# Windowed attention: membership matrix built directly in fp32, fp32 PE transposes, and a new PSUM layout for the transposes and Vector scratch

A Trainium2 kernel in raw Bass, reviewed for correctness before it was run.

## The reference

~~~python
import numpy as np
import jax
import jax.numpy as jnp
def _softmax(x, axis=-1):
    return jax.nn.softmax(x, axis=axis)
def _gelu(x):
    return jax.nn.gelu(x, approximate=True)
def _silu(x):
    return jax.nn.silu(x)
def _sigmoid(x):
    return jax.nn.sigmoid(x)
def _layernorm(x, axis=-1, eps=1e-05):
    m = jnp.mean(x, axis=axis, keepdims=True)
    v = jnp.var(x, axis=axis, keepdims=True)
    return (x - m) / jnp.sqrt(v + eps)
def _scatter_add(tgt, idx, src, axis=0):
    return tgt.at[idx].add(src)
def _segment_sum(src, seg, n):
    return jax.ops.segment_sum(src, seg, n)
kernel_name = 'mk_gnn_ffn_d1_gnn_r8_6ff0ff'
def setup_inputs(seed: int=0):
    np.random.seed(seed)
    _w = jnp.asarray
    def _rec_inputs():
        import jax
        import jax.numpy as jnp
        _gk = jax.random.key(seed)
        x = -0.0002117 + 1 * jax.random.normal(jax.random.fold_in(_gk, 1), (6250, 512), jnp.float32)
        src = jax.random.randint(jax.random.fold_in(_gk, 2), (100000,), 0, 6250, jnp.int32)
        dst = jnp.minimum((6250 * jax.random.uniform(jax.random.fold_in(_gk, 3), (100000,)) ** 2.0).astype(jnp.int32), 49999)
        _o = jnp.argsort(dst, stable=True)
        src = src[_o]
        dst = dst[_o]
        edge_attr_8 = jax.random.uniform(jax.random.fold_in(_gk, 12), (100000, 8), jnp.float32, 0.0, 1)
        return (x, src, dst, edge_attr_8)
    x, src, dst, edge_attr_8 = _rec_inputs()
    def _L0_gnn_setup():
        import jax, jax.numpy as jnp
        import numpy as np
        N = 6250
        E = 100000
        IN_DIM = 512
        OUT_DIM = 64
        NUM_HEADS = 8
        NEG_SLOPE = 0.2
        key = jax.random.key(seed)
        ks = jax.random.split(key, 8)
        feat = jax.random.normal(ks[0], (N, IN_DIM), dtype=jnp.float32)
        dist = jax.random.uniform(ks[1], (E, NUM_HEADS), dtype=jnp.float32)
        src = jax.random.randint(ks[2], (E,), 0, N, dtype=jnp.int32)
        dst = jax.random.randint(ks[3], (E,), 0, N, dtype=jnp.int32)
        W = jax.random.normal(ks[4], (NUM_HEADS * OUT_DIM, IN_DIM), dtype=jnp.float32) / np.sqrt(IN_DIM)
        b = jax.random.normal(ks[5], (NUM_HEADS * OUT_DIM,), dtype=jnp.float32) * 0.01
        w_att_src = jax.random.normal(ks[6], (NUM_HEADS, OUT_DIM), dtype=jnp.float32)
        w_att_dst = jax.random.normal(ks[7], (NUM_HEADS, OUT_DIM), dtype=jnp.float32)
        return {'feat': feat, 'dist': dist, 'src': src, 'dst': dst, 'W': W, 'b': b, 'w_att_src': w_att_src, 'w_att_dst': w_att_dst}
    _L0_gnn_all = _L0_gnn_setup()
    _L0_gnn_in = {k: v for k, v in _L0_gnn_all.items() if k in ('W', 'b', 'w_att_src', 'w_att_dst')}
    del _L0_gnn_all
    def _L0_ffn_setup():
        import jax, jax.numpy as jnp
        import numpy as np
        MARK_AX, OP_ADD, OP_SUB = (0, 1, 2)
        ALU_LO, ALU_HI = (16, 32)
        AX_CARRY_LO, AX_CARRY_HI = (48, 64)
        OPCODE_BASE = 80
        OUTPUT_LO, OUTPUT_HI, CARRY = (128, 144, 160)
        NIB_A, NIB_B, OP_START = (0, 1, 10)
        RESULT, CARRY_OUT = (100, 101)
        GE_POS, GE_DIM = (8, 160)
        OPC_ADD, OPC_SUB = (25, 26)
        B, S, D = (8, 512, 512)
        def _decode_nibble(x, base):
            return jnp.argmax(x[..., base:base + 16] > 0.5, axis=-1).astype(x.dtype)
        def _pipeline(h, W, b):
            for i in range(3):
                h = jnp.einsum('bspd,od->bspo', h, W[i]) + b[i]
                if i < 2:
                    h = jax.nn.relu(h)
            return h
        key = jax.random.key(seed)
        kx, k1, k2, k3, k4 = jax.random.split(key, 5)
        x_bd = jax.random.uniform(kx, (B, S, D), dtype=jnp.float32)
        Wa = jax.random.normal(k1, (3, GE_DIM, GE_DIM), dtype=jnp.float32) * 0.05
        ba = jax.random.normal(k2, (3, GE_DIM), dtype=jnp.float32) * 0.05
        Ws = jax.random.normal(k3, (3, GE_DIM, GE_DIM), dtype=jnp.float32) * 0.05
        bs = jax.random.normal(k4, (3, GE_DIM), dtype=jnp.float32) * 0.05
        return {'x_bd': x_bd, 'Wa': Wa, 'ba': ba, 'Ws': Ws, 'bs': bs}
    _L0_ffn_all = _L0_ffn_setup()
    _L0_ffn_in = {k: v for k, v in _L0_ffn_all.items() if k in ('Wa', 'ba', 'Ws', 'bs')}
    del _L0_ffn_all
    return {'x': x, 'src': src, 'dst': dst, 'edge_attr_8': edge_attr_8, 'L0_gnn_W': _L0_gnn_in['W'], 'L0_gnn_b': _L0_gnn_in['b'], 'L0_gnn_w_att_src': _L0_gnn_in['w_att_src'], 'L0_gnn_w_att_dst': _L0_gnn_in['w_att_dst'], 'L0_ffn_Wa': _L0_ffn_in['Wa'], 'L0_ffn_ba': _L0_ffn_in['ba'], 'L0_ffn_Ws': _L0_ffn_in['Ws'], 'L0_ffn_bs': _L0_ffn_in['bs']}
def reference(x, src, dst, edge_attr_8, L0_gnn_W, L0_gnn_b, L0_gnn_w_att_src, L0_gnn_w_att_dst, L0_ffn_Wa, L0_ffn_ba, L0_ffn_Ws, L0_ffn_bs):
    import jax
    import jax.numpy as jnp
    def _L0_gnn_ref(feat, dist, src, dst, W, b, w_att_src, w_att_dst):
        import jax, jax.numpy as jnp
        import numpy as np
        N = 6250
        E = 100000
        IN_DIM = 512
        OUT_DIM = 64
        NUM_HEADS = 8
        NEG_SLOPE = 0.2
        h = jax.nn.leaky_relu(feat @ W.T + b, negative_slope=NEG_SLOPE)
        h = h.reshape(N, NUM_HEADS, OUT_DIM)
        e_src = jnp.sum(h * w_att_src, axis=-1)
        e_dst = jnp.sum(h * w_att_dst, axis=-1)
        e = jax.nn.leaky_relu(e_src[src] + e_dst[dst], negative_slope=NEG_SLOPE)
        m = jax.ops.segment_max(e, dst, num_segments=N)
        ex = jnp.exp(e - m[dst])
        s = jax.ops.segment_sum(ex, dst, num_segments=N)
        a = ex / s[dst] * dist
        msg = h[src] * a[:, :, None]
        out = jax.ops.segment_sum(msg, dst, num_segments=N)
        return out.reshape(N, NUM_HEADS * OUT_DIM)
    def _L0_ffn_ref(x_bd, Wa, ba, Ws, bs):
        import jax, jax.numpy as jnp
        import numpy as np
        MARK_AX, OP_ADD, OP_SUB = (0, 1, 2)
        ALU_LO, ALU_HI = (16, 32)
        AX_CARRY_LO, AX_CARRY_HI = (48, 64)
        OPCODE_BASE = 80
        OUTPUT_LO, OUTPUT_HI, CARRY = (128, 144, 160)
        NIB_A, NIB_B, OP_START = (0, 1, 10)
        RESULT, CARRY_OUT = (100, 101)
        GE_POS, GE_DIM = (8, 160)
        OPC_ADD, OPC_SUB = (25, 26)
        B, S, D = (8, 512, 512)
        def _decode_nibble(x, base):
            return jnp.argmax(x[..., base:base + 16] > 0.5, axis=-1).astype(x.dtype)
        def _pipeline(h, W, b):
            for i in range(3):
                h = jnp.einsum('bspd,od->bspo', h, W[i]) + b[i]
                if i < 2:
                    h = jax.nn.relu(h)
            return h
        x = x_bd
        Bsz, seq, _ = x.shape
        x_ge = jnp.zeros((Bsz, seq, GE_POS, GE_DIM), dtype=x.dtype)
        x_ge = x_ge.at[..., 0, NIB_A].set(_decode_nibble(x, ALU_LO))
        x_ge = x_ge.at[..., 1, NIB_A].set(_decode_nibble(x, ALU_HI))
        x_ge = x_ge.at[..., 0, NIB_B].set(_decode_nibble(x, AX_CARRY_LO))
        x_ge = x_ge.at[..., 1, NIB_B].set(_decode_nibble(x, AX_CARRY_HI))
        x_ge = x_ge.at[..., :, OP_START + OPC_ADD].set(x[..., OPCODE_BASE + OPC_ADD][..., None])
        x_ge = x_ge.at[..., :, OP_START + OPC_SUB].set(x[..., OPCODE_BASE + OPC_SUB][..., None])
        mark = x[..., MARK_AX] > 0.5
        m_add = mark & (x[..., OP_ADD] > 0.5)
        m_sub = mark & ~(x[..., OP_ADD] > 0.5) & (x[..., OP_SUB] > 0.5)
        active = (m_add | m_sub).astype(x.dtype)
        y_add = _pipeline(x_ge, Wa, ba)
        y_sub = _pipeline(x_ge, Ws, bs)
        y = jnp.where(m_add[..., None, None], y_add, jnp.where(m_sub[..., None, None], y_sub, x_ge))
        res_lo = jnp.clip(jnp.round(y[..., 0, RESULT]), 0, 15).astype(jnp.int32)
        res_hi = jnp.clip(jnp.round(y[..., 1, RESULT]), 0, 15).astype(jnp.int32)
        oh_lo = jax.nn.one_hot(res_lo, 16, dtype=x.dtype) * active[..., None]
        oh_hi = jax.nn.one_hot(res_hi, 16, dtype=x.dtype) * active[..., None]
        carry = (jnp.round(y[..., 1, CARRY_OUT]) > 0.5).astype(x.dtype) * active
        out = x
        out = out.at[..., OUTPUT_LO:OUTPUT_LO + 16].add(2.0 * oh_lo)
        out = out.at[..., OUTPUT_HI:OUTPUT_HI + 16].add(2.0 * oh_hi)
        out = out.at[..., CARRY].add(carry)
        return out
    x = x + _L0_gnn_ref(_layernorm(x, axis=-1), edge_attr_8, src, dst, L0_gnn_W, L0_gnn_b, L0_gnn_w_att_src, L0_gnn_w_att_dst)
    x = x + _L0_ffn_ref(_layernorm(x, axis=-1)[None], L0_ffn_Wa, L0_ffn_ba, L0_ffn_Ws, L0_ffn_bs)[0]
    return x
_drawn_inputs = setup_inputs
def setup_inputs(seed=0):
    import zlib
    import numpy as np
    out = dict(_drawn_inputs(seed))
    spreads = {}
    factors = {'L0_gnn_b': 8.0}
    for name, (base, spread) in spreads.items():
        noise = np.random.default_rng([zlib.crc32(name.encode()), seed]).standard_normal(out[name].shape)
        drawn = base * np.exp(spread * noise) if base else spread * noise
        out[name] = jnp.asarray(drawn.astype(out[name].dtype))
    for name, factor in factors.items():
        out[name] = (out[name] * factor).astype(out[name].dtype)
    return out
~~~

## The kernel before

This version passed the check below.

Parts that the change does not touch are left out, as marked.

~~~python
from contextlib import ExitStack
import concourse.bass as bass
import numpy as np
from concourse import mybir
F32 = mybir.dt.float32
I32 = mybir.dt.int32
BF16 = mybir.dt.bfloat16
ALU = mybir.AluOpType
ACT = mybir.ActivationFunctionType
AX = mybir.AxisListType.X
P = 128
N, D, HEADS, E = 6250, 512, 8, 100000
HD = D // HEADS
SLOPE = 0.2
EPS = 1e-5
NODE_TILES = -(-N // P)
NODES = NODE_TILES * P
ROWS = NODES + P
NOWHERE = NODES
DC = D // P
HALF = D // 2 + HEADS // 2
ROW = 2 * HALF
GROUP = 7
CARRY_ROW = 32
GROUP_EDGES = P * GROUP - 1
GROUPS = -(-E // GROUP_EDGES)
EDGE_TILES = GROUPS * GROUP
TINY = 1e-30
FAR = 1 << 20
LOWEST = -3e38
SAFE_WIDTH = 64.0
RMAX = bass.bass_isa.ReduceOp.max
GE = 160
REM = GE - P
RESULT, CARRY_OUT = 100, 101
NIB_A, NIB_B, OP_ADD_IN, OP_SUB_IN = 0, 1, 35, 36
X_OP_ADD, X_OP_SUB = 105, 106
OPS_AT = 16
PAIRS = OPS_AT + 18
COMBOS = [(0, 0), (0, 1), (1, 0), (1, 1)]
OUTS = 6
CHUNK = 4
CHUNKS = NODE_TILES // CHUNK
# ... lines 44 to 63 left out
def reused(turn, slots=2):
    return not (isinstance(turn, int) and turn < slots)
def dma_count(turn, slot, slots=2):
    if isinstance(turn, int):
        return 16 * ((turn - slot) // slots + 1)
# ... lines 69 to 86 left out
def project(nc, top, banks, t, keep):
    with ExitStack() as ctx:
        def sb(name, shape, dt=F32):
            return ctx.enter_context(nc.sbuf_tensor(name, shape, dt))
        def sem(name):
            return top.enter_context(nc.semaphore(name))
# ... lines 93 to 131 left out
        CONSTS = 6 * 16
        last = NODE_TILES - 1
        with nc.Block() as block:
            @block.sync
            def _(sp):
# ... lines 137 to 144 left out
                load(1, 1)
                sp.dma_start(keep["ident"][:, :], t["ident"]).then_inc(s_const, 16)
                sp.dma_start(wt[:, :, :], t["wt"].rearrange("(c p) n -> p c n", p=P)).then_inc(s_const, 16)
                sp.dma_start(bias3[:, :], t["bias3"]).then_inc(s_const, 16)
# ... lines 149 to 261 left out
            @block.scalar
            def _(act):
                def leaky(n, s):
                    act.wait_ge(s_h, n + 1)
                    if reused(n):
                        act.wait_ge(s_row, n - 1)
                    nc.scalar.activation(leak[:, s, :], ps_h[s][:, :], ACT.Copy, scale=SLOPE).then_inc(s_leak, 1)
                def sqrt(n, s):
                    act.wait_ge(s_ve, n + 1)
                    if reused(n):
                        act.wait_ge(s_rstd, n - 1)
                    nc.scalar.activation(std[:, s, :], var_eps[:, s, :], ACT.Sqrt).then_inc(s_std, 1)
                def keep_src(n, s):
                    act.wait_ge(s_esrc, n + 1)
                    nc.scalar.activation(by_half(keep["esrc"][:, bass.ds(n * HEADS, HEADS)]),
                                         row_heads(hrow[:, s, :]), ACT.Copy).then_inc(s_kept, 1)
                sqrt(0, 0)
                for n, s in turns(act, NODE_TILES):
                    act.wait_ge(s_tr, n + 1)
                    if reused(n):
                        act.wait_ge(s_h, n - 1)
                    nc.scalar.activation(xnT[:, s, :], ps_t[s][:, :], ACT.Copy).then_inc(s_xnT, 1)
                    if not (isinstance(n, int) and n == last):
# ... lines 285 to 292 left out
def attend_any(nc, top, banks, t, keep, branch_semaphores):
    with ExitStack() as ctx:
        def sb(name, shape, dt=F32):
            return ctx.enter_context(nc.sbuf_tensor(name, shape, dt))
        def sem(name):
            branch_semaphores.append(top.enter_context(nc.semaphore(name)))
# ... lines 299 to 334 left out
        s_ap, s_mp = sem("a_put"), sem("m_put")
        names = "dst_wide dstT penalty e_wide eT masked mnew diffs exps msg sums anew".split()
        done = {k: sem("any_" + k) for k in names}
        chain = "same earlier n_earlier put_f score e tile_max coef".split()
        s_chain = sem("any_chain")
        s_scaled = sem("any_scaled")
        with nc.Block() as block:
# ... lines 342 to 368 left out
            def _(dve):
                dve.wait_ge(s_load, 16)
                def over_values(heads):
                    return by_half(heads).unsqueeze(3).to_broadcast([P, 2, HEADS // 2, HD])
                for n in edge_turns(dve):
                    def step(name, ins):
# ... lines 375 to 382 left out
                    dve.wait_ge(s_dc, n + 1)
                    nc.vector.tensor_copy(dst_wide[:, :], dcol[:, 0:1].to_broadcast([P, P])
                                          ).then_inc(done["dst_wide"], 1)
                    dve.wait_ge(done["dstT"], n + 1)
                    step("same", nc.vector.tensor_scalar(same[:, :], wide_t[:, 0:P], dcol[:, 0:1], None,
                                                         ALU.is_equal))
                    nc.vector.tensor_scalar(penalty[:, :], same[:, :], -1.0, -LOWEST, ALU.add,
                                            ALU.mult).then_inc(done["penalty"], 1)
# ... lines 391 to 396 left out
                    dve.wait_ge(s_m, 16 * (n + 1))
                    step("score", nc.vector.tensor_tensor(by_half(score[:, :]), row_heads(grow[:, :]),
                                                          by_half(mrow[:, HEADS:2 * HEADS]), ALU.add))
                    step("e", nc.vector.scalar_tensor_tensor(e[:, :], score[:, :], SLOPE, score[:, :], ALU.mult,
                                                             ALU.max))
                    nc.vector.tensor_copy(e_wide[:, :, :], e[:, :].unsqueeze(2).to_broadcast([P, HEADS, P])
                                          ).then_inc(done["e_wide"], 1)
                    dve.wait_ge(done["eT"], n + 1)
                    dve.wait_ge(done["penalty"], n + 1)
                    half = HEADS // 2
                    for b in range(2):
                        last = nc.vector.tensor_tensor(
                            masked[:, b * half:(b + 1) * half, :],
                            e_t[b][:, :].rearrange("p (h c) -> p h c", h=half),
                            penalty[:, :].unsqueeze(1).to_broadcast([P, half, P]), ALU.add)
                        if b == 0:
                            last.then_inc(done["masked"], 1)
# ... lines 414 to 425 left out
                    dve.wait_ge(done["exps"], n + 1)
                    step("coef", nc.vector.tensor_tensor(
                        coef[:, :], exps[:, HEADS:2 * HEADS],
                        dist[:, bass.ds(n, 1), :].rearrange("p o h -> p (o h)"), ALU.mult))
                    nc.vector.tensor_tensor(wide(msg[:, :]), row_values(grow[:, :]), over_values(coef[:, :]), ALU.mult
                                            ).then_inc(done["msg"], 1)
                    dve.wait_ge(s_a, 16 * (n + 1))
                    nc.vector.tensor_tensor(row_values(arow[:, :]), row_values(arow[:, :]),
# ... lines 434 to 436 left out
                    dve.wait_ge(s_scaled, 2 * (n + 1))
                    dve.wait_ge(done["sums"], n + 1)
                    nc.vector.tensor_tensor(row_values(anew[:, :]), row_values(arow[:, :]), wide(sums[:, :]), ALU.add
                                            ).then_inc(done["anew"], 1)
                    nc.vector.tensor_tensor(row_heads(anew[:, :]), row_heads(arow[:, :]),
                                            by_half(weights[:, 0:HEADS]), ALU.add).then_inc(done["anew"], 1)
            @block.scalar
            def _(act):
                for n in edge_turns(act):
                    act.wait_ge(done["diffs"], 2 * (n + 1))
                    nc.scalar.activation(exps[:, :], diffs[:, :], ACT.Exp).then_inc(done["exps"], 1)
            @block.tensor
            def _(pe):
                for n in edge_turns(pe):
                    pe.wait_ge(done["dst_wide"], n + 1)
                    nc.tensor.transpose(wide_t[:, 0:P], dst_wide[:, :], keep["ident"][:, :]
                                        ).then_inc(done["dstT"], 1)
                    pe.wait_ge(done["e_wide"], n + 1)
                    for h in range(HEADS):
                        k = h % (HEADS // 2)
                        last = nc.tensor.transpose(e_t[h // (HEADS // 2)][:, k * P:(k + 1) * P], e_wide[:, h, :],
                                                   keep["ident"][:, :])
                    last.then_inc(done["eT"], 1)
                    pe.wait_ge(done["msg"], n + 1)
                    nc.tensor.matmul(sums[:, :], same[:, :], msg[:, :], start=True, stop=True)
                    nc.tensor.matmul(weights[:, 0:HEADS], same[:, :], exps[:, HEADS:2 * HEADS], start=True,
                                     stop=True).then_inc(done["sums"], 1)
def prepare(nc, top, banks, t, keep):
    with ExitStack() as ctx:
        def sb(name, shape, dt=F32):
            return ctx.enter_context(nc.sbuf_tensor(name, shape, dt))
        def sem(name):
            return top.enter_context(nc.semaphore(name))
# ... lines 470 to 484 left out
        s_bases = sem("bases_spread")
        names = "base dstf rel_max esrc_max negated steps base_int excess far shift ed_copies zero_rows".split()
        d = {k: sem("prep_" + k) for k in names}
        s_chain = sem("prep_chain")
# ... lines 489 to 492 left out
        with nc.Block() as block:
# ... lines 494 to 511 left out
            def _(dve):
# ... lines 513 to 531 left out
                dve.wait_ge(d["dstf"], 1)
                step(nc.vector.tensor_tensor(rel, rel, keep["bases"][:, :].unsqueeze(2)
                                                    .to_broadcast(group_dst), ALU.subtract))
                step(nc.vector.memset(rel[CARRY_ROW:CARRY_ROW + 1, :, 0], 0.0))
                nc.vector.tensor_reduce(spread[:, 0:GROUPS], rel, AX, ALU.max).then_inc(d["rel_max"], 1)
# ... lines 537 to 545 left out
                step(nc.vector.tensor_tensor(
                    raised[:, :, :], edst, reach[:, G2:G2 + HEADS].unsqueeze(1)
                    .to_broadcast([P, NODE_TILES, HEADS]), ALU.add))
                nc.vector.scalar_tensor_tensor(shifts[:, 0:NODE_TILES, HEADS:], raised[:, :, :], SLOPE,
                                               raised[:, :, :], ALU.mult, ALU.max).then_inc(d["shift"], 1)
                dve.wait_ge(d["shift"], 1)
                dve.wait_ge(d["ed_copies"], 2)
                dve.wait_ge(d["zero_rows"], 3)
                split3(nc.vector, dve.wait_ge, parts, shifts[:, :, :], shifts3[:, :, 0, :], shifts3[:, :, 1, :],
                       shifts3[:, :, 2, :], shifts_rest[:, :, :])
                step(nc.vector.tensor_tensor(width[:, :], reach[:, G2:G2 + HEADS],
                                                      reach[:, G2 + HEADS:], ALU.add))
                measures = (over[:, :], reach[:, 0:GROUPS], reach[:, GROUPS:G2], width[:, :])
                for i, measure in enumerate(measures):
                    nc.vector.tensor_reduce(excess[:, i:i + 1], measure, AX, ALU.max).then_inc(d["excess"], 1)
                dve.wait_ge(d["excess"], len(measures))
                for i, limit in enumerate((0.0, float(P - 1), 0.0, SAFE_WIDTH)):
                    nc.vector.tensor_scalar(keep["excess"][:, i:i + 1], excess[:, i:i + 1], limit, None, ALU.is_gt
                                            ).then_inc(d["far"], 1)
                dve.wait_ge(d["far"], len(measures))
                step(nc.vector.tensor_reduce(keep["general"][:, :], keep["excess"][:, :], AX, ALU.max))
def attend_windows(nc, top, psum, t, keep, branch_semaphores):
    with ExitStack() as ctx:
        def sb(name, shape, dt=F32):
            return ctx.enter_context(nc.sbuf_tensor(name, shape, dt))
        def sem(name):
            return branch_semaphores.pop() if branch_semaphores else top.enter_context(nc.semaphore(name))
        S = 4
        PARTS = 6 * HEADS
        ident16 = sb("ident16", [P, P], BF16)
        gathered = sb("gathered", [P, S, GROUP, ROW])
        member16 = sb("member16", [P, S, GROUP, P], BF16)
        member = sb("member", [P, S, GROUP, P])
        memberT = sb("memberT", [P, S, GROUP, P], BF16)
        window = sb("window", [P, S, PARTS], BF16)
        at_dst = sb("at_dst", [P, GROUP, 2 * HEADS])
        score = sb("w_score", [P, GROUP, HEADS])
        leaky = sb("w_leaky", [P, GROUP, HEADS])
        diff = sb("w_diff", [P, S, GROUP, HEADS])
        summed = sb("summed", [P, S, ROW])
        node_sb = sb("node_no", [P, P])
        member_t = psum[:, 4, :].bitcast(BF16)
        coef = psum[:, 5, 0:GROUP * HEADS]
        node_no = psum[:, 5, GROUP * HEADS:GROUP * HEADS + P]
        s_no, s_no_kept = sem("node_no_loaded"), sem("node_no_kept")
        s_pool_on = sem("w_pool_went_on")
        s_i16 = sem("ident16_set")
        s_g = [sem(f"w_gathered{i}") for i in range(S)]
        s_put = [sem(f"w_stored{i}") for i in range(S)]
        s_carry = sem("w_carry_put")
        s_win = [sem(f"w_window_loaded{i}") for i in range(S)]
        names = ("member16 member member_t memberT edge_dst at_dst score leaky diff ex coef msg sums evac").split()
        d = {k: sem("w_" + k) for k in names}
        def filled(g, per):
            return per * (g // S + 1)
        def sums_of(slot):
            return psum[:, 2 * (slot % 2):2 * (slot % 2) + 2, 0:HALF]
        def edge_dst(slot):
            return psum[:, 6 + slot % 2, 0:GROUP * PARTS]
        def rounds(lead, drain):
            for u in range(-lead, GROUPS + drain):
                yield u, u % S
        def stage(u, slot, lag, do):
            if not 0 <= u - lag < GROUPS:
                return
            do(u - lag, (slot - lag) % S)
        def old(g, slots=S):
            return g >= slots
        with nc.Block() as block:
            @block.sync
            def _(sp):
                sp.dma_start(node_sb[:, :], t["node_no"]).then_inc(s_no, 16)
                def base_of(g):
                    return sp.value_load(keep["bases_int"][0:1, g:g + 1], min_val=0, max_val=NODES)
                def load_window(g, s):
                    base = base_of(g)
                    if old(g):
                        sp.wait_ge(d["edge_dst"], g - S + 1)
                    sp.dma_start(window[:, s, :], t["shifts"][bass.ds(base, P), :]).then_inc(s_win[s], 16)
                def store(g, s):
                    base = base_of(g)
                    if old(g, 1):
                        before = (s - 1) % S
                        sp.wait_ge(s_put[before], filled(g - 1, 16))
                    sp.wait_ge(d["evac"], g + 1)
                    sp.dma_start(t["agg"][bass.ds(base, P), :], summed[:, s, :]).then_inc(s_put[s], 16)
                def carry_in(g, s):
                    to = gathered[CARRY_ROW:CARRY_ROW + 1, s, 0, :]
                    if not old(g, 1):
                        sp.wait_ge(d["msg"], 1)
                        sp.dma_start(to, t["h"][NODES:NODES + 1, :]).then_inc(s_carry, 16)
                        return
                    base = base_of(g)
                    before = (s - 1) % S
                    sp.wait_ge(s_put[before], filled(g - 1, 16))
                    sp.wait_ge(d["msg"], g * GROUP + 1)
                    sp.dma_start(to, t["agg"][bass.ds(base, 1), :]).then_inc(s_carry, 16)
                for u, slot in rounds(2, 1):
                    stage(u, slot, -2, load_window)
                    stage(u, slot, 1, store)
                    stage(u, slot, 0, carry_in)
                for g in range(GROUPS - S, GROUPS):
                    sp.wait_ge(s_put[g % S], filled(g, 16))
            @block.gpsimd
            def _(pool):
                for g in range(GROUPS):
                    s = g % S
                    if old(g):
                        wait_alone(pool, d["sums"], g - S + 1, s_pool_on)
                    for j in range(GROUP):
                        pool.indirect_dma_start(
                            out=gathered[:, s, j, :], out_offset=None, in_=t["h"][:, :],
                            in_offset=bass.IndirectOffsetOnAxis(ap=keep["src"][:, g, j:j + 1], axis=0)
                        ).then_inc(s_g[s], 16)
            @block.vector
            def _(dve):
                def make_member(g, s):
                    if old(g):
                        dve.wait_ge(d["member_t"], g - S + 1)
                        dve.wait_ge(d["member"], g - S + 1)
                    nc.vector.tensor_tensor(
                        member16[:, s, :, :], node_no.unsqueeze(1).to_broadcast([P, GROUP, P]),
                        keep["rel"][:, g * GROUP:(g + 1) * GROUP].unsqueeze(2).to_broadcast([P, GROUP, P]),
                        ALU.is_equal).then_inc(d["member16"], 1)
                def scores(g, s):
                    dve.wait_ge(d["edge_dst"], g + 1)
                    nc.vector.tensor_reduce(
                        at_dst[:, :, :], edge_dst(s).rearrange("p (j q c) -> p j c q", j=GROUP, q=3), AX, ALU.add
                    ).then_inc(d["at_dst"], 1)
                    dve.wait_ge(d["at_dst"], g + 1)
                    dve.wait_ge(s_g[s], filled(g, 16 * GROUP))
                    nc.vector.tensor_tensor(tiles_by_half(score[:, :, :]), rows_heads(gathered[:, s, :, :]),
                                            tiles_by_half(at_dst[:, :, 0:HEADS]), ALU.add).then_inc(d["score"], 1)
                    dve.wait_ge(d["score"], g + 1)
                    nc.vector.scalar_tensor_tensor(leaky[:, :, :], score[:, :, :], SLOPE, score[:, :, :], ALU.mult,
                                                   ALU.max).then_inc(d["leaky"], 1)
                    dve.wait_ge(d["leaky"], g + 1)
                    if old(g):
                        dve.wait_ge(d["ex"], g - S + 1)
                    nc.vector.tensor_tensor(diff[:, s, :, :], leaky[:, :, :], at_dst[:, :, HEADS:], ALU.subtract
                                            ).then_inc(d["diff"], 1)
                def messages(g, s):
                    dve.wait_ge(d["ex"], g + 1)
                    nc.vector.tensor_tensor(
                        tiles_by_half(coef.rearrange("p (j h) -> p j h", j=GROUP)), rows_heads(gathered[:, s, :, :]),
                        tiles_by_half(keep["dist"][:, g * GROUP:(g + 1) * GROUP, :]), ALU.mult
                    ).then_inc(d["coef"], 1)
                    dve.wait_ge(d["coef"], g + 1)
                    for j in range(GROUP):
                        values = row_values(gathered[:, s, j, :])
                        nc.vector.tensor_tensor(
                            values, values, by_half(coef[:, j * HEADS:(j + 1) * HEADS]).unsqueeze(3)
                            .to_broadcast([P, 2, HEADS // 2, HD]), ALU.mult).then_inc(d["msg"], 1)
                dve.wait_ge(s_no, 16)
                nc.vector.tensor_copy(node_no, node_sb[:, :]).then_inc(s_no_kept, 1)
                dve.wait_ge(s_no_kept, 1)
                for u, slot in rounds(1, 0):
                    stage(u, slot, 0, scores)
                    stage(u, slot, -1, make_member)
                    stage(u, slot, 0, messages)
            @block.tensor
            def _(pe):
                def transpose(g, s):
                    pe.wait_ge(d["member16"], g + 1)
                    if old(g, 1):
                        pe.wait_ge(d["memberT"], g)
                    for j in range(GROUP):
                        last = nc.tensor.transpose(member_t[:, j * P:(j + 1) * P], member16[:, s, j, :],
                                                   ident16[:, :])
                    last.then_inc(d["member_t"], 1)
                def at_edges(g, s):
                    pe.wait_ge(d["memberT"], g + 1)
                    pe.wait_ge(s_win[s], filled(g, 16))
                    if old(g, 2):
                        pe.wait_ge(d["at_dst"], g - 1)
                    for j in range(GROUP):
                        last = nc.tensor.matmul(edge_dst(s)[:, j * PARTS:(j + 1) * PARTS], memberT[:, s, j, :],
                                                window[:, s, :], start=True, stop=True)
                    last.then_inc(d["edge_dst"], 1)
                def add_tile(g, s, j, start, stop):
                    for a in range(2):
                        last = nc.tensor.matmul(sums_of(s)[:, a, :], member[:, s, j, :],
                                                gathered[:, s, j, a * HALF:(a + 1) * HALF], start=start, stop=stop)
                    return last
                def add_first(g, s):
                    pe.wait_ge(d["member"], g + 1)
                    if old(g, 2):
                        pe.wait_ge(d["evac"], g - 1)
                    for j in range(1, 5):
                        pe.wait_ge(d["msg"], g * GROUP + j + 1)
                        add_tile(g, s, j, j == 1, False)
                def add_rest(g, s):
                    for j in range(5, GROUP):
                        pe.wait_ge(d["msg"], g * GROUP + j + 1)
                        add_tile(g, s, j, False, False)
                    pe.wait_ge(s_carry, 16 * (g + 1))
                    add_tile(g, s, 0, False, True).then_inc(d["sums"], 1)
                pe.wait_ge(s_i16, 1)
                for u, slot in rounds(1, 0):
                    stage(u, slot, -1, transpose)
                    stage(u, slot, 0, add_first)
                    stage(u, slot, -1, at_edges)
                    stage(u, slot, 0, add_rest)
            @block.scalar
            def _(act):
                def copy(out, in_):
                    return nc.scalar.activation(out, in_, ACT.Copy)
                def exps(g, s):
                    act.wait_ge(d["diff"], g + 1)
                    nc.scalar.activation(rows_heads(gathered[:, s, :, :]), tiles_by_half(diff[:, s, :, :]), ACT.Exp
                                         ).then_inc(d["ex"], 1)
                def widen_member(g, s):
                    act.wait_ge(d["member16"], g + 1)
                    if old(g):
                        act.wait_ge(d["sums"], g - S + 1)
                    copy(member[:, s, :, :], member16[:, s, :, :]).then_inc(d["member"], 1)
                def turn_member(g, s):
                    act.wait_ge(d["member_t"], g + 1)
                    if old(g):
                        act.wait_ge(d["edge_dst"], g - S + 1)
                    copy(memberT[:, s, :, :], member_t[:, 0:GROUP * P].rearrange("p (j c) -> p j c", j=GROUP)
                         ).then_inc(d["memberT"], 1)
                def evacuate(g, s):
                    act.wait_ge(d["sums"], g + 1)
                    if old(g):
                        act.wait_ge(s_put[s], filled(g - S, 16))
                    copy(summed[:, s, :].rearrange("p (a w) -> p a w", a=2), sums_of(s)).then_inc(d["evac"], 1)
                copy(ident16[:, :], keep["ident"][:, :]).then_inc(s_i16, 1)
                for u, slot in rounds(1, 1):
                    stage(u, slot, 0, exps)
                    stage(u, slot, 1, evacuate)
                    stage(u, slot, -1, widen_member)
                    stage(u, slot, -1, turn_member)
def finish(nc, top, banks, t, keep):
    with ExitStack() as ctx:
        def sb(name, shape, dt=F32):
            return ctx.enter_context(nc.sbuf_tensor(name, shape, dt))
        def sem(name):
            return top.enter_context(nc.semaphore(name))
        C = CHUNK
        w1 = sb("w1", [PAIRS, 5, P])
        w1_part = [sb(f"w1_part{i}", [PAIRS, 5, P], BF16) for i in range(3)]
        w1_rest = sb("w1_rest", [PAIRS, 5, P])
        w1_sum = [sb(f"w1_sum{i}", [PAIRS, 5, P], BF16) for i in range(3)]
        w1_pick = sb("w1_pick", [PAIRS, 3])
        w2 = sb("w2", [P, 13, P])
        w3 = sb("w3", [P, 5, 8])
        b2 = sb("b2", [P, 5])
        b3 = sb("b3", [P, 8])
        countdown = sb("countdown", [P, 64])
        digits = sb("digits", [P, 2, 16])
        x = sb("x_in", [P, 2, C, D])
        agg = sb("agg_in", [P, 2, C, ROW])
        y = sb("y", [P, 2, C, D])
        res = sb("res", [P, 2, C, D])
        wsum = sb("wsum", [P, C, HEADS])
        rsum = sb("rsum", [P, C, HEADS])
        stats = sb("fstats", [P, C, 6])
        mean_var = sb("fmean_var", [P, C, 2])
# ... lines 805 to 811 left out
        ops_rest = sb("ops_rest", [P, C, 2])
        ident16 = sb("fident16", [P, P], BF16)
        flags = sb("flags", [P, C, 3])
        both = sb("both", [P, 2, C, 2])
# ... lines 816 to 838 left out
        parts = {k: sem("w1_" + k) for k in ("hi", "rest", "mid", "lo")}
        s_w1, s_i16 = sem("w1_split"), sem("fin_ident16_set")
        per_chunk = ("wsum rsum x1 var_eps std rstd res best first ops_hi ops_rest ops_mid ops_rest2 ops_lo "
                     "feats_nibbles flags both m_add all "
                     "m_sub active active2 feats_t featsT mm h1 h2 y3 v3 added subbed value clipped shifted "
                     "rounded carry carried").split()
        per_tile = "scaled stats mean_var y hits hot placed".split()
        d = {k: sem("fin_" + k) for k in per_chunk + per_tile}
        def chunks(eng):
# ... lines 848 to 853 left out
        LAST = NODE_TILES - CHUNKS * C
# ... lines 855 to 857 left out
        with nc.Block() as block:
# ... lines 859 to 918 left out
            @block.scalar
            def _(act):
                def sqrt(c, k):
                    act.wait_ge(d["var_eps"], c + 1)
                    nc.scalar.activation(std[:, 0:k], var_eps[:, 0:k], ACT.Sqrt).then_inc(d["std"], 1)
                def features(c, k):
                    w = k * P
                    act.wait_ge(d["feats_t"], c + 1)
                    if reused(c, 1):
                        act.wait_ge(d["mm"], 10 * (c - 1) + 5)
                    nc.scalar.activation(featsT[:, 0:w], feats_t[0:PAIRS, 0:w], ACT.Copy).then_inc(d["featsT"], 1)
                def relu1(c, k):
                    w = k * P
                    for i, g in enumerate(ORDER1):
                        act.wait_ge(d["mm"], 10 * c + i + 1)
                        nc.scalar.activation(h1[:, g, 0:w], layer[g][:, 0:w], ACT.Relu).then_inc(d["h1"], 1)
                def relu2(c, k, groups):
                    w = k * P
                    for g in groups:
                        act.wait_ge(d["mm"], 10 * c + 5 + g + 1)
                        if reused(c, 1):
                            act.wait_ge(d["y3"], c)
                        nc.scalar.activation(h2[:, g, 0:w], layer[(5 + g) % 6][:, 0:w], ACT.Relu,
                                             bias=b2[:, g:g + 1]).then_inc(d["h2"], 1)
                act.wait_ge(s_w, 8 * 16)
                nc.scalar.activation(ident16[:, :], keep["ident"][:, :], ACT.Copy).then_inc(s_i16, 1)
                sqrt(0, C)
                features(0, C)
                for c, s, k in chunks(act):
                    relu1(c, k)
                    if not is_last(c):
# ... lines 950 to 956 left out
                    relu2(c, k, (3, 4))
            @block.tensor
            def _(pe):
                def transpose(c, s, k):
# ... lines 961 to 965 left out
                    for j in range(k):
                        last = nc.tensor.transpose(feats_t[0:PAIRS, j * P:(j + 1) * P], feats[:, s, j, :],
                                                   ident16[:, :])
                    last.then_inc(d["feats_t"], 1)
                def layer1(c, k):
                    w = k * P
                    pe.wait_ge(d["featsT"], c + 1)
                    for g in ORDER1:
                        if reused(c, 1) and g < 4:
                            pe.wait_ge(d["h2"], 5 * (c - 1) + g + 2)
                        nc.tensor.matmul(layer[g][:, 0:w], w1_sum[2][:, g, :], featsT[:, 0:w], start=True,
                                         stop=True).then_inc(d["mm"], 1)
                def layer2(c, k, groups):
                    w = k * P
                    for g in groups:
# ... lines 981 to 986 left out
                        for i, (weights, units) in enumerate(pairs):
                            last = nc.tensor.matmul(bank[:, 0:w], w2[:, weights, :], h1[:, units, 0:w],
                                                    start=(i == 0), stop=(i == len(pairs) - 1))
                        last.then_inc(d["mm"], 1)
                def layer3(c, k, tiles):
# ... lines 992 to 995 left out
                    for j in tiles:
                        for g in range(5):
                            last = nc.tensor.matmul(y3[:, 8 * j:8 * j + 8], h2[:, g, j * P:(j + 1) * P],
                                                    w3[:, g, :], start=(g == 0), stop=(g == 4))
                    if tiles[-1] == k - 1:
                        last.then_inc(d["y3"], 1)
                pe.wait_ge(s_w, 8 * 16)
                pe.wait_ge(s_ones, 2)
                pe.wait_ge(s_i16, 1)
                pe.wait_ge(s_w1, 3)
                transpose(0, 0, C)
# ... lines 1007 to 1022 left out
            def _(dve):
# ... lines 1024 to 1099 left out
                def tail(c, s, k):
# ... lines 1101 to 1129 left out
                    for j in range(k):
                        nc.vector.tensor_tensor(hot[:, j, :, :], digits[:, :, :],
                                                rounded[:, j, 0:2].unsqueeze(2).to_broadcast([P, 2, 16]),
                                                ALU.is_equal).then_inc(d["hot"], 1)
                    nc.vector.scalar_tensor_tensor(carry[:, 0:k], rounded[:, 0:k, 2], 0.5, active[:, s, 0:k],
                                                   ALU.is_gt, ALU.mult).then_inc(d["carry"], 1)
# ... lines 1136 to 1164 left out
ROUNDER = 1.5 * 2.0 ** 23
SHAPES = {
# ... lines 1167 to 1171 left out
def program(nc, t):
    with ExitStack() as top:
        def sb(name, shape, dt=F32):
            return top.enter_context(nc.sbuf_tensor("k_" + name, shape, dt))
        keep = {
# ... lines 1177 to 1184 left out
            "ident": top.enter_context(nc.sbuf_tensor("ident", [P, P], F32)),
            "esrc": top.enter_context(nc.sbuf_tensor("esrc", [P, NODE_TILES * HEADS], F32)),
            "edst": top.enter_context(nc.sbuf_tensor("edst", [P, NODE_TILES * HEADS], F32)),
        }
        psum = top.enter_context(nc.psum_tensor("bank", [P, 8, 512], F32))
        banks = [psum[:, i, :] for i in range(8)]
        t["h"] = nc.dram_tensor("table_h", (ROWS, ROW), F32).ap()
        t["agg"] = nc.dram_tensor("table_agg", (ROWS, ROW), F32).ap()
        t["maxima"] = nc.dram_tensor("table_maxima", (ROWS, 2 * HEADS), F32).ap()
        t["shifts"] = nc.dram_tensor("table_shifts", (ROWS, 6 * HEADS), BF16).ap()
# ... lines 1195 to 1200 left out
        with nc.Else():
            attend_windows(nc, top, psum, t, keep, branch_semaphores)
        finish(nc, top, banks, t, keep)
def layout(x, src, dst, edge_attr_8, L0_gnn_W, L0_gnn_b, L0_gnn_w_att_src, L0_gnn_w_att_dst,
# ... lines 1205 to 1259 left out
    a["countdown"] = np.broadcast_to(np.tile(16.0 - np.arange(16), 4).astype(np.float32), (P, 64))
    a["digits"] = np.broadcast_to(np.arange(16).astype(np.float32), (P, 2, 16))
    return a
def kernel(**inputs):
# ... lines 1264 to 1269 left out
    for name, shape in SHAPES.items():
        assert arrays["in_" + name].shape == shape, name
        dt = mybir.dt.from_np(arrays["in_" + name].dtype)
        t[name] = nc.dram_tensor("in_" + name, shape, dt, kind="ExternalInput").ap()
    t["out"] = nc.dram_tensor("out", (N, D), F32, kind="ExternalOutput").ap()
# ... lines 1275 to 1277 left out
~~~

## The change

The windowed attention stage used to build a bf16 membership matrix, transpose that copy, and have the Scalar engine widen it to fp32 for the summing matmuls. This version has the Vector engine write the fp32 matrix once, and both the transposes and the sums read it, so the bf16 buffer, the bf16 identity and one Scalar copy per group go away. The fp32 transposes need two PSUM banks. The coefficients and the node numbers therefore move into the unused columns behind the two edge-value banks.

~~~diff
--- before.py
+++ after.py
@@ -571,11 +571,9 @@
         def sem(name):
             return branch_semaphores.pop() if branch_semaphores else top.enter_context(nc.semaphore(name))
         S = 4
         PARTS = 6 * HEADS
-        ident16 = sb("ident16", [P, P], BF16)
         gathered = sb("gathered", [P, S, GROUP, ROW])
-        member16 = sb("member16", [P, S, GROUP, P], BF16)
         member = sb("member", [P, S, GROUP, P])
         memberT = sb("memberT", [P, S, GROUP, P], BF16)
         window = sb("window", [P, S, PARTS], BF16)
         at_dst = sb("at_dst", [P, GROUP, 2 * HEADS])
@@ -583,19 +581,18 @@
         leaky = sb("w_leaky", [P, GROUP, HEADS])
         diff = sb("w_diff", [P, S, GROUP, HEADS])
         summed = sb("summed", [P, S, ROW])
         node_sb = sb("node_no", [P, P])
-        member_t = psum[:, 4, :].bitcast(BF16)
-        coef = psum[:, 5, 0:GROUP * HEADS]
-        node_no = psum[:, 5, GROUP * HEADS:GROUP * HEADS + P]
+        member_t = psum[:, 4:6, :].rearrange("p b c -> p (b c)")
+        coef = psum[:, 6, GROUP * PARTS:GROUP * PARTS + GROUP * HEADS]
+        node_no = psum[:, 7, GROUP * PARTS:GROUP * PARTS + P]
         s_no, s_no_kept = sem("node_no_loaded"), sem("node_no_kept")
         s_pool_on = sem("w_pool_went_on")
-        s_i16 = sem("ident16_set")
         s_g = [sem(f"w_gathered{i}") for i in range(S)]
         s_put = [sem(f"w_stored{i}") for i in range(S)]
         s_carry = sem("w_carry_put")
         s_win = [sem(f"w_window_loaded{i}") for i in range(S)]
-        names = ("member16 member member_t memberT edge_dst at_dst score leaky diff ex coef msg sums evac").split()
+        names = ("member member_t memberT edge_dst at_dst score leaky diff ex coef msg sums evac").split()
         d = {k: sem("w_" + k) for k in names}
         def filled(g, per):
             return per * (g // S + 1)
         def sums_of(slot):
@@ -660,14 +657,13 @@
             @block.vector
             def _(dve):
                 def make_member(g, s):
                     if old(g):
-                        dve.wait_ge(d["member_t"], g - S + 1)
-                        dve.wait_ge(d["member"], g - S + 1)
+                        dve.wait_ge(d["sums"], g - S + 1)
                     nc.vector.tensor_tensor(
-                        member16[:, s, :, :], node_no.unsqueeze(1).to_broadcast([P, GROUP, P]),
+                        member[:, s, :, :], node_no.unsqueeze(1).to_broadcast([P, GROUP, P]),
                         keep["rel"][:, g * GROUP:(g + 1) * GROUP].unsqueeze(2).to_broadcast([P, GROUP, P]),
-                        ALU.is_equal).then_inc(d["member16"], 1)
+                        ALU.is_equal).then_inc(d["member"], 1)
                 def scores(g, s):
                     dve.wait_ge(d["edge_dst"], g + 1)
                     nc.vector.tensor_reduce(
                         at_dst[:, :, :], edge_dst(s).rearrange("p (j q c) -> p j c q", j=GROUP, q=3), AX, ALU.add
@@ -705,14 +701,14 @@
                     stage(u, slot, 0, messages)
             @block.tensor
             def _(pe):
                 def transpose(g, s):
-                    pe.wait_ge(d["member16"], g + 1)
+                    pe.wait_ge(d["member"], g + 1)
                     if old(g, 1):
                         pe.wait_ge(d["memberT"], g)
                     for j in range(GROUP):
-                        last = nc.tensor.transpose(member_t[:, j * P:(j + 1) * P], member16[:, s, j, :],
-                                                   ident16[:, :])
+                        last = nc.tensor.transpose(member_t[:, j * P:(j + 1) * P], member[:, s, j, :],
+                                                   keep["ident"][:, :])
                     last.then_inc(d["member_t"], 1)
                 def at_edges(g, s):
                     pe.wait_ge(d["memberT"], g + 1)
                     pe.wait_ge(s_win[s], filled(g, 16))
@@ -739,9 +735,8 @@
                         pe.wait_ge(d["msg"], g * GROUP + j + 1)
                         add_tile(g, s, j, False, False)
                     pe.wait_ge(s_carry, 16 * (g + 1))
                     add_tile(g, s, 0, False, True).then_inc(d["sums"], 1)
-                pe.wait_ge(s_i16, 1)
                 for u, slot in rounds(1, 0):
                     stage(u, slot, -1, transpose)
                     stage(u, slot, 0, add_first)
                     stage(u, slot, -1, at_edges)
@@ -753,13 +748,8 @@
                 def exps(g, s):
                     act.wait_ge(d["diff"], g + 1)
                     nc.scalar.activation(rows_heads(gathered[:, s, :, :]), tiles_by_half(diff[:, s, :, :]), ACT.Exp
                                          ).then_inc(d["ex"], 1)
-                def widen_member(g, s):
-                    act.wait_ge(d["member16"], g + 1)
-                    if old(g):
-                        act.wait_ge(d["sums"], g - S + 1)
-                    copy(member[:, s, :, :], member16[:, s, :, :]).then_inc(d["member"], 1)
                 def turn_member(g, s):
                     act.wait_ge(d["member_t"], g + 1)
                     if old(g):
                         act.wait_ge(d["edge_dst"], g - S + 1)
@@ -769,13 +759,11 @@
                     act.wait_ge(d["sums"], g + 1)
                     if old(g):
                         act.wait_ge(s_put[s], filled(g - S, 16))
                     copy(summed[:, s, :].rearrange("p (a w) -> p a w", a=2), sums_of(s)).then_inc(d["evac"], 1)
-                copy(ident16[:, :], keep["ident"][:, :]).then_inc(s_i16, 1)
                 for u, slot in rounds(1, 1):
                     stage(u, slot, 0, exps)
                     stage(u, slot, 1, evacuate)
-                    stage(u, slot, -1, widen_member)
                     stage(u, slot, -1, turn_member)
 def finish(nc, top, banks, t, keep):
     with ExitStack() as ctx:
         def sb(name, shape, dt=F32):
~~~

## The check

The check is the build for the chip, then a run in the instruction-level simulator with its race detector on. The run must end, and the outputs must be finite and agree with the reference within bounds. The ways it can end:

A. it passes
B. a data race: two accesses to the same memory (SBUF, PSUM or DRAM) that nothing orders, a PSUM bank conflict among them
C. a semaphore race: a wait that different increments can meet, or an increment or clear that is not ordered with a wait and can change what the wait sees
D. deadlock or hang: instructions wait on each other for ever, whether the build finds the cycle, the simulator stops, or the run times out
E. NaN or inf turns up in an output or on the way
F. wrong values: finite, but they differ from the reference by more than the check allows
G. a read of memory that was never written or still holds another tile's data, or an access out of bounds
H. the build refuses the kernel: no space, an operand or instruction that the hardware rules do not allow, or a check of the builder such as low-precision accumulation
I. the chip stops the program with an error

## The review, before the run

The risk lies in the PSUM move, so the banks come first.

**Banks 4 and 5 (`member_t`).** Seven fp32 transposes of 128 columns put four in bank 4 and three in bank 5, and none crosses a bank. PE writes them after `pe.wait_ge(d["memberT"], g)`, and the Scalar engine reads them after `d["member_t"]`. The Scalar read spans two banks, as the existing `sums_of(s)` copy already does. Input, identity and output are all fp32. Safe.

**Bank 7 (`node_no`, columns 336 to 463).** The slice fits in 512 columns. `make_member(u+1)` reads it after `scores(u)`, which waited for `d["edge_dst"] >= u+1`, so `at_edges(u)` has finished. `at_edges(u+1)` needs `memberT`, which needs `member_t`, which needs the `member` increment of that same `make_member`. Each read is ordered on both sides. `start=True` on the edge matmuls clears only written-bits, so the node numbers survive.

**Bank 6 (`coef`, columns 336 to 391).** The bytes are disjoint from `edge_dst`, which uses columns 0 to 335, but the bank is now shared with PE writes for every even group. In the old layout bank 5 was touched by the Vector engine alone.

- The Vector engine runs `scores(u)`, `make_member(u+1)`, `messages(u)`. The last writes `coef`, then reads it in seven multiplies, j = 0 to 6.
- PE runs `transpose(u+1)`, `add_first(u)`, `at_edges(u+1)`, `add_rest(u)`.
- `add_first` loops over `range(1, 5)`, so its last wait is `d["msg"] >= 7u+5`. That covers j = 0 to 4 only.
- `at_edges(u+1)` then waits for `memberT >= u+2`, the window load, and `at_dst >= u`. None of these follows multiplies 5 and 6 of group u.
- The waits for those two are in `add_rest(u)`, after `at_edges(u+1)`.

Take u = 1. `at_edges(2)` writes bank 6 once `msg >= 12`, while the multiplies that bring `msg` to 13 and 14 may still be reading `coef` from bank 6. The Scalar path gives no indirect edge: `turn_member(2)` follows `exps(1)` and `evacuate(0)`, neither of which depends on those multiplies. With 112 groups this recurs for every even target group from 2 to 110.

The Trainium skill's PSUM page says that accesses by two engines to one bank and quadrant collide even at disjoint columns. The edge matmuls and the multiplies both span all 128 partitions. The `coef` write itself is safe, because it lies after `at_edges(u)` and before `msg` 7u+5. When u is even the target is bank 7 and there is no clash.

Timing might keep the two apart, since PE must finish tile 4 first. No semaphore guarantees it.

**`member` slots.** `make_member(g)` waits for `d["sums"] >= g-3`. The matmul that increments `sums` comes after `transpose(g-4)` and every `add_tile(g-4)` in PE order. The removed Scalar reader needs no wait. Safe.

**Semaphore counts.** `member` rises once per group, from the Vector engine only, and is awaited at g+1 by `transpose` and `add_first`. `member16` and `s_i16` are gone on every engine.

**Deadlock.** In round u the new Vector wait needs `sums` of group u-3. Its messages and carry depend only on earlier Vector work, so there is no cycle.

**Space and operands.** SBUF use falls. No Vector instruction takes two PSUM tensor inputs, and all PSUM writes are fp32.

**Initialisation.** `keep["ident"]` is loaded in an earlier block, and `node_no` is awaited through `s_no_kept`.

**Numerics.** The matrix holds 0 and 1, exact in fp32 and in the bf16 `memberT`.

The place that deserves the least trust is `coef` in bank 6 against `at_edges` of the next even group. A detector that looks at bytes alone would let it through; one that works by bank should report it.

A 27%, B 64%, C 1%, D 2%, E 1%, F 2%, G 1%, H 2%, I 0%.

Forecast: B

## The result

The version failed with a data race.

~~~text
PsumBankConflict: PSUM bank conflict (core 0): PE WRITE(bank) and the earlier DVE READ(bank) both use PSUM bank 6, partitions 0-31, and nothing orders them: the earlier instruction is DVE instruction #512 and engine PE is only synchronized with DVE instructions through #510. Two engines may not access one 2048-byte PSUM bank within the same 32-partition quadrant at the same time, reads included and whether or not their bytes overlap (here partitions 0-127 on DVE and 0-127 on PE): the bank is one single-ported RAM per partition and the hardware does not arbitrate. On trn2 the NEFF runs to completion and NRT reports TRAINIUM_NC_ERROR_TYPE_PSUM_COLLISION (NRT_EXEC_COMPLETED_WITH_ERR, code 1004), a colliding read can return corrupted data and a colliding Activation or DVE write is mostly dropped; measured for every pairing of a PE write, an Activation read or write and a DVE read or write in one block, clean across quadrants and across banks. Order the two with a semaphore wait, or put them on different banks. (neuron-cc's scheduler fences such pairs, in a pass concourse does not run; Tile serializes the accesses to each PSUM bank.)
Prior Instruction I-8892 : DVE TensorTensor out=[dt.float32@gathered_set+6760:[[14560, 128], [260, 2], [1, 256]]] in=[dt.float32@gathered_set+6760:[[14560, 128], [260, 2], [1, 256]], dt.float32@bank_set+3456:[[4096, 128], [1, 8], [0, 64]]] op=AluOpType.mult  update:S[w_msg]++1
Current Instruction I-11392 :  PE Matmult wait:S[put_idx_set]>=1 out=[dt.float32@bank_set+3072:[[4096, 128], [1, 48]]] in=[dt.bfloat16@window_set+96:[[192, 128], [1, 48]], dt.bfloat16@memberT_set+1792:[[3584, 128], [1, 128]]] start_tensor_calc=True stop_tensor_calc=True tile_size=(128, 128) tile_position=(0, 0) 
~~~

## The repair

A later version passed the same check. Against the failing version:

~~~diff
--- before.py
+++ after.py
@@ -577,34 +577,34 @@
         memberT = sb("memberT", [P, S, GROUP, P], BF16)
         window = sb("window", [P, S, PARTS], BF16)
         at_dst = sb("at_dst", [P, GROUP, 2 * HEADS])
         score = sb("w_score", [P, GROUP, HEADS])
         leaky = sb("w_leaky", [P, GROUP, HEADS])
         diff = sb("w_diff", [P, S, GROUP, HEADS])
         summed = sb("summed", [P, S, ROW])
         node_sb = sb("node_no", [P, P])
         member_t = psum[:, 4:6, :].rearrange("p b c -> p (b c)")
-        coef = psum[:, 6, GROUP * PARTS:GROUP * PARTS + GROUP * HEADS]
-        node_no = psum[:, 7, GROUP * PARTS:GROUP * PARTS + P]
+        coef = psum[:, 6, 0:GROUP * HEADS]
+        node_no = psum[:, 6, GROUP * HEADS:GROUP * HEADS + P]
         s_no, s_no_kept = sem("node_no_loaded"), sem("node_no_kept")
         s_pool_on = sem("w_pool_went_on")
         s_g = [sem(f"w_gathered{i}") for i in range(S)]
         s_put = [sem(f"w_stored{i}") for i in range(S)]
         s_carry = sem("w_carry_put")
         s_win = [sem(f"w_window_loaded{i}") for i in range(S)]
         names = ("member member_t memberT edge_dst at_dst score leaky diff ex coef msg sums evac").split()
         d = {k: sem("w_" + k) for k in names}
         def filled(g, per):
             return per * (g // S + 1)
         def sums_of(slot):
             return psum[:, 2 * (slot % 2):2 * (slot % 2) + 2, 0:HALF]
         def edge_dst(slot):
-            return psum[:, 6 + slot % 2, 0:GROUP * PARTS]
+            return psum[:, 7, 0:GROUP * PARTS]
         def rounds(lead, drain):
             for u in range(-lead, GROUPS + drain):
                 yield u, u % S
         def stage(u, slot, lag, do):
             if not 0 <= u - lag < GROUPS:
                 return
             do(u - lag, (slot - lag) % S)
         def old(g, slots=S):
             return g >= slots
@@ -706,20 +706,20 @@
                     if old(g, 1):
                         pe.wait_ge(d["memberT"], g)
                     for j in range(GROUP):
                         last = nc.tensor.transpose(member_t[:, j * P:(j + 1) * P], member[:, s, j, :],
                                                    keep["ident"][:, :])
                     last.then_inc(d["member_t"], 1)
                 def at_edges(g, s):
                     pe.wait_ge(d["memberT"], g + 1)
                     pe.wait_ge(s_win[s], filled(g, 16))
-                    if old(g, 2):
-                        pe.wait_ge(d["at_dst"], g - 1)
+                    if old(g, 1):
+                        pe.wait_ge(d["at_dst"], g)
                     for j in range(GROUP):
                         last = nc.tensor.matmul(edge_dst(s)[:, j * PARTS:(j + 1) * PARTS], memberT[:, s, j, :],
                                                 window[:, s, :], start=True, stop=True)
                     last.then_inc(d["edge_dst"], 1)
                 def add_tile(g, s, j, start, stop):
                     for a in range(2):
                         last = nc.tensor.matmul(sums_of(s)[:, a, :], member[:, s, j, :],
                                                 gathered[:, s, j, a * HALF:(a + 1) * HALF], start=start, stop=stop)
                     return last
~~~

## Which parts matter

Each of these was run through the same check:

- only the part of the repair at lines 586 to 587 (from `coef = psum[:, 6, GROUP * PARTS:GROUP * PARTS + GROUP * HEADS]`) of the failing version: failed with a data race, as before
- only the part of the repair at lines 601 to 601 (from `return psum[:, 6 + slot % 2, 0:GROUP * PARTS]`) of the failing version: passed the check
- only the part of the repair at lines 715 to 716 (from `if old(g, 2):`) of the failing version: failed with a data race, as before

## Why

**The fault.** The change put `coef` behind the edge values in bank 6: `coef = psum[:, 6, GROUP * PARTS:GROUP * PARTS + GROUP * HEADS]`. It left `return psum[:, 6 + slot % 2, 0:GROUP * PARTS]` as it was, so PE writes bank 6 for every even group. The columns are disjoint (0 to 335 against 336 to 391), but the bank is the same and both engines span partitions 0 to 127. In the passing version the same scratch sat in bank 5, which no other engine touched in this stage.

**Reading the message.**
- The Vector multiply addresses `gathered` at 6760 = 3640 + 6·520, so slot 1, j = 6. Its second input is at 3456 = 6·512 + 336 + 48, the j = 6 coefficients in bank 6.
- The matmul reads `window` at 96 = 2·48 and `memberT` at 1792 = 2·896, so slot 2, j = 0. It writes 3072 = 6·512, the start of bank 6.
- The matmul carries a wait for value 1. Of the three waits in `at_edges`, for a group in slot 2, only `pe.wait_ge(d["at_dst"], g - 1)` can give 1, and then g = 2. The printed semaphore name is an older one, since `sem` takes semaphores from `branch_semaphores`.
- The multiply belongs to group 1. Group 5's multiplies come after `make_member(6)`, which waits for `sums >= 3`, and PE raises `sums` that far only after `at_edges(2)`.

**Order of events.** In round 1, PE runs `transpose(2)`, `add_first(1)`, `at_edges(2)`, `add_rest(1)`. The loop `for j in range(1, 5):` ends with a wait for `msg >= 12`, which covers multiplies j = 0 to 4. Multiplies 5 and 6 are awaited only in `add_rest(1)`, after the write. This fits PE being synchronized through #510 when j = 6 is #512, if the back-to-back multiplies are numbered consecutively.

**The repair.** The run of parts points to the line that makes `edge_dst` always `psum[:, 7, 0:GROUP * PARTS]`. Alone it passes, because PE then never writes bank 6 in this stage and only the Vector engine uses it. This cures the conflict rather than hiding it: `coef` no longer shares a bank with PE writes.

With that line alone `node_no` still shares bank 7 with the edge values, but those accesses are ordered. `make_member(g)` finishes before `transpose(g)`, which comes before `at_edges(g)`. `make_member(g+1)` follows `scores(g)`, which waits for `edge_dst`.

One buffer for the edge values is also enough under the old `at_dst` wait. `at_edges(g)` needs `memberT` of g, hence `make_member(g)`. That follows `scores(g-1)`, which waits for `at_dst >= g` before its second operation. The second buffer therefore gave no overlap.

**The other parts.** Moving `coef` and `node_no` to the front of bank 6 fails alone, because `edge_dst` still writes bank 6 on even groups. The stronger wait, `pe.wait_ge(d["at_dst"], g)`, fails alone, because `at_dst` rises before the multiplies and says nothing about j = 5 and 6. Given the `edge_dst` line, neither is needed: the move also takes `node_no` out of bank 7 into the bank that the Vector engine then has to itself, and the wait states directly an order that already holds.

**Not settled.** Making PE wait for all seven multiplies before `at_edges` would also supply the missing order; not run. The evidence does not show whether the two instructions overlapped in simulated time, since the message speaks only of missing order.

## On a chip

Yes, if the two overlap in time. The Trainium skill's PSUM page reports that a PE write against a Vector read in one bank and quadrant raises a collision error (status 1004) even at disjoint columns, and that the read mostly returns wrong data, which here could mean wrong coefficients in messages 5 and 6. No chip run of this kernel is shown, so how often the overlap would happen is unknown.

## The review in hindsight

The review forecast B and named the buffer, the bank and the group pair of the reported conflict, and two multiplies, 5 and 6, of which the tool's message shows the second. The deciding step was setting the Vector order against the PE order and noticing that `add_first` loops over `range(1, 5)`, so that its last wait is `msg >= 7u+5`, while the waits for j = 5 and 6 stand in `add_rest`, after `at_edges(u+1)`. It then checked the Scalar path for an indirect edge and found none.

It also treated the bank, not the bytes, as the unit of conflict. A check of column ranges alone would have found `coef` disjoint from `edge_dst` and stopped there. Its finding that `node_no` in bank 7 is ordered on both sides agrees with the passing run of the `edge_dst` line alone, which keeps `node_no` there. No real flaw shows in the argument.

## What to carry to other kernels

When a change moves scratch into the spare columns of a PSUM bank, list every engine that touches that bank on every trip, including trips that alternate banks through a slot index. Disjoint columns do not make two engines safe there; they need a semaphore order, or different banks or quadrants. Find the last reader of the scratch in its engine's order and check that the other engine waits for that instruction before it next touches the bank, and check the opposite direction too: a wait partway through a run of increments, such as five of seven, covers only that part.
